# A change to a kernel

A Trainium2 kernel in raw Bass. Each change is traced through the code before it is run; then its result is given, and at the end why.

## The inputs

From the reference program:

~~~python
kernel_name = 'mk_adaln_ffn_d2_seqx_r8_b5ac9a'
~~~

The reference program's inputs, by name, type and shape:

~~~text
x: float32 [32, 32, 256]
itok_B_0_7: int32 [32]
fside_8xS_0: float32 [8, 32]
itok_B_1_198: int32 [32]
L0_cond_weights: float32 [8, 32, 32]
L0_ffn_w1: float32 [1024, 256]
L0_ffn_b1: float32 [1024]
L0_ffn_w2: float32 [256, 1024]
L0_ffn_b2: float32 [256]
L1_cond_weights: float32 [200, 32, 32]
L1_ffn_wa: float32 [256, 16]
L1_ffn_rg: float32 [16, 256, 128]
L1_ffn_rgb: float32 [16, 128]
L1_ffn_rw1: float32 [16, 256, 128]
L1_ffn_rb1: float32 [16, 128]
L1_ffn_rw2: float32 [16, 128, 256]
L1_ffn_rb2: float32 [16, 256]
L1_ffn_sg: float32 [2, 256, 128]
L1_ffn_sgb: float32 [2, 128]
L1_ffn_sw1: float32 [2, 256, 128]
L1_ffn_sb1: float32 [2, 128]
L1_ffn_sw2: float32 [2, 128, 256]
L1_ffn_sb2: float32 [2, 256]
~~~

## The kernel

This version passes the check below. Parts that the changes do not touch are left out, as marked.

~~~python
import numpy as np
import concourse.bass as bass
from concourse import mybir
from contextlib import ExitStack
P = 128
B, C, D = 32, 32, 256
NT = B * C // P
BT = P // C
KD = D // P
F1 = 1024
KF = F1 // P
E, SH, TOPK = 16, 2, 2
F = 128
N0, N1 = 8, 200
EPS_RMS, EPS_Q, QMAX = 1e-6, 1e-5, 127.0
MAGIC = 1.5 * 2.0 ** 23
NS = (B * C * TOPK + E * (P - 1)) // P
RING = 4
WCOLS = 3 * D
DO = 2 * D
def gate_at(k):
    return 2 * F * k
def up_at(k):
    return 2 * F * k + F
def adaln_moe(nc, x, idx, table0, table1, w1t, b1, w2t, b2, wa, wshared, bshared, wrouted, brouted, bdown, out):
    f32, bf16, i32, u32 = mybir.dt.float32, mybir.dt.bfloat16, mybir.dt.int32, mybir.dt.uint32
    ALU, ACT, AX = mybir.AluOpType, mybir.ActivationFunctionType, mybir.AxisListType
    ctx = ExitStack()
    with ctx:
        def sb(name, shape, dt=f32):
            return ctx.enter_context(nc.sbuf_tensor(name, shape, dt))
        def ps(name, shape, dt=f32):
            return ctx.enter_context(nc.psum_tensor(name, shape, dt))
        def sem(name):
            return ctx.enter_context(nc.semaphore(name))
        def sems(name, n):
            return [sem(f"{name}{i}") for i in range(n)]
        slot_in = nc.dram_tensor("slot_in", [NS * P, D], f32).ap()
        slot_out = nc.dram_tensor("slot_out", [NS * P, D], f32).ap()
        idx_sb = sb("idx_sb", [P, 2, B], i32)
        pidx = sb("pidx", [P, 1], i32)
        cidx = sb("cidx", [P, 1], i32)
        rowidx = sb("rowidx", [P, 2, NT], i32)
        cond0 = sb("cond0", [P, NT, C + 1])
        cond1 = sb("cond1", [P, NT, C])
        blk0 = sb("blk0", [P, NT, P])
        blk1 = sb("blk1", [P, NT, P])
        blkmask = sb("blkmask", [P, BT])
        x_sb = sb("x_sb", [P, NT, D])
        xb_sb = sb("xb_sb", [P, NT, D])
        x1_sb = sb("x1_sb", [P, NT, D])
        y_sb = sb("y_sb", [P, NT, D])
        yT_sb = sb("yT_sb", [P, KD, NT, P])
        raw = sb("raw", [P, 2 * KD * F1])
        w1_sb = raw[:, 0:KD * F1].rearrange("p (k o) -> p k o", k=KD)
        w2_sb = raw[:, KD * F1:].rearrange("p (k o) -> p k o", k=KF)
        brow = raw[:, :].rearrange("p (e n) -> p e n", e=E)
        w1s = sb("w1s", [P, KD, F1], bf16)
# ... lines 59 to 64 left out
        bdown_sb = sb("bdown_sb", [E + SH, D])
        ones_f = sb("ones_f", [P, P])
        ones_b = sb("ones_b", [P, P], bf16)
        before_b = sb("before_b", [P, P], bf16)
        ident_f = sb("ident_f", [P, P])
        ident_b = sb("ident_b", [P, P], bf16)
        zeros = sb("zeros", [P, 1, D])
        h0 = sb("h0", [P, NT, D])
        junk = sb("junk", [P, F1])
        junk0 = sb("junk0", [P, 2, D])
        st = [sb(f"stats{n}", [P, 8, NT]) for n in range(2)]
        halfneg = sb("halfneg", [P, NT])
        arena = sb("arena", [P, (NT + 4) * F1])
# ... lines 78 to 81 left out
        picked = arena[:, 0:NT * TOPK * D].rearrange("p (g n) -> p g n", g=NT)
# ... lines 83 to 88 left out
        topf = sb("topf", [P, NT, TOPK])
# ... lines 90 to 103 left out
        first = sb("first", [P, E])
# ... lines 105 to 109 left out
        slot = sb("slot", [P, NT, TOPK], i32)
        past = sb("past", [P, NS, E])
        texf = sb("texf", [P, NS])
        tex = sb("tex", [P, NS], i32)
        wsh = sb("wsh", [P, SH, WCOLS])
        bsh = sb("bsh", [P, 2, SH])
        shg = sb("shg", [P, 2, 4 * P])
        shy = sb("shy", [P, SH, NT * P])
        base = x1_sb
        xr = x_sb[:, 0:RING, :]
        xrT = sb("xrT", [P, 2, KD, P])
        gub = sb("gub", [P, 2, 2 * F])
        gl = sb("gl", [P, 2, F])
        yr = sb("yr", [P, 2, F])
        yrT = sb("yrT", [P, 2, P])
        bt = sb("bt", [P, RING, 2 * F])
        rr = x_sb[:, RING:2 * RING, :]
        res = h0
        SS, AMAX, VAR, RINV, LIM, INV, SCALE, DEQ = range(8)
        S = [ps(f"S{i}", [P, 512]) for i in range(2)]
        T = [ps(f"T{i}", [P, 512]) for i in range(2)]
        M = [ps(f"M{i}", [P, 1024]) for i in range(2)]
        def T_f(i, n):
            return T[i][:, 0:n * P].rearrange("p (k m) -> p k m", m=P)
        def group(names):
            return (sem(n) for n in names.split())
        d_idx, d_x, d_w1, d_w2, d_b, d_bx, d_wa, d_wsh, d_zero, d_brow = group("d_idx d_x d_w1 d_w2 d_b d_bx d_wa d_wsh d_zero d_brow")
        d_cond0 = sems("d_cond0_", NT)
        d_cond1, d_scatter, d_out = group("d_cond1 d_scatter d_out")
        d_we, d_xr, d_rr = sems("d_we", E), sems("d_xr", RING), sems("d_rr", RING)
        d_pick = sems("d_pick", NT)
        p_const, p_pow, p_blk1, p_xb, p_own, p_bias = group("p_const p_pow p_blk1 p_xb p_own p_bias")
        v_own, v_zero, v_row, v_blk0, v_abs, v_mean, v_h0, v_max0, v_var, v_scale = group(
            "v_own v_zero v_row v_blk0 v_abs v_mean v_h0 v_max0 v_var v_scale")
        v_turned, v_pre, v_max1, v_x1, v_chosen, v_comb, v_slot, v_tex = group(
            "v_turned v_pre v_max1 v_x1 v_chosen v_comb v_slot v_tex")
        v_shy, v_base, v_xrT, v_gub, v_yr, v_res = group("v_shy v_base v_xrT v_gub v_yr v_res")
        a_sign, a_sq0, a_rq0, a_gelu, a_sq1, a_rq1, a_y, a_aff, a_shg, a_gl, a_yrT, a_rr = group(
            "a_sign a_sq0 a_rq0 a_gelu a_sq1 a_rq1 a_y a_aff a_shg a_gl a_yrT a_rr")
        t_mean, t_c0, t_turn, t_mm1, t_mm2, t_c1, t_logit, t_rank, t_tot = group(
            "t_mean t_c0 t_turn t_mm1 t_mm2 t_c1 t_logit t_rank t_tot")
        t_sh, t_base, t_xr, t_gu, t_yr, t_dn = group("t_sh t_base t_xr t_gu t_yr t_dn")
        HALF = NT // 2
        LAG_UP, LAG_GELU, LAG_MAX, LAG_Q1, LAG_TURN, LAG_DOWN, LAG_C1, LAG_YT, LAG_LOGIT = 1, 2, 3, 7, 8, 9, 10, 11, 12
        STEPS = NT + LAG_LOGIT
        def at(i, lag):
            return i - lag if 0 <= i - lag < NT else None
        turns = {}
        for i in range(STEPS):
# ... lines 159 to 165 left out
        def _(sp):
            sp.dma_start(idx_sb[:, :, :], idx.partition_broadcast(P)).then_inc(d_idx, 16)
            sp.dma_start(w1_sb, w1t.rearrange("(k p) o -> p k o", p=P)).then_inc(d_w1, 16)
            sp.wait_ge(d_cond0[HALF - 1], 16)
            sp.dma_start(w2_sb, w2t.rearrange("(k p) o -> p k o", p=P)).then_inc(d_w2, 16)
            sp.dma_start(b1_sb[:, :], b1.partition_broadcast(P)).then_inc(d_b, 16)
            sp.dma_start(wa_sb[:, :, :], wa.rearrange("(k p) e -> p k e", p=P)).then_inc(d_wa, 16)
            sp.dma_start(bdown_sb[:, :], bdown).then_inc(d_wa, 16)
            for e in range(SH):
                sp.dma_start(wsh[:, e, :], wshared[e]).then_inc(d_wsh, 16)
            sp.dma_start(bsh[:, :, :], bshared).then_inc(d_wsh, 16)
            sp.wait_ge(v_zero, 1)
            sp.wait_ge(t_c0, NT)
            sp.dma_start(slot_in.rearrange("(t p) d -> p t d", p=P),
                         zeros[:, :, :].to_broadcast([P, NS, D])).then_inc(d_zero, 16)
            sp.wait_ge(a_sign, 2)
            sp.wait_ge(v_abs, 2)
            sp.dma_start(brow, brouted.partition_broadcast(P)).then_inc(d_brow, 16)
            for e in range(E):
                last = ((e + 1) * WCOLS - 1) // F1
                sp.wait_ge(a_rq1, min(last + 1, NT))
                if last >= NT:
                    sp.wait_ge(a_gelu, NT)
                if last >= NT + 2:
                    sp.wait_ge(t_turn, turns["q1b", NT - 1] + 1)
                sp.dma_start(wres[:, e, :], wrouted[e]).then_inc(d_we[e], 16)
            def load(t, s, n):
                if n:
                    sp.wait_ge(t_xr, t - RING + 1)
                sp.dma_start(xr[:, s, :], slot_in[bass.ds(t * P, P), :]).then_inc(d_xr[s], 16)
            def store(t, s):
                sp.wait_ge(a_rr, t + 1)
                sp.dma_start(slot_out[bass.ds(t * P, P), :], rr[:, s, :]).then_inc(d_rr[s], 16)
            sp.wait_ge(d_scatter, 16 * NT * TOPK)
            for t in range(RING):
                load(t, t, 0)
            for i in range(NS + 3):
                if i + RING < NS:
                    load(i + RING, i % RING, i // RING + 1)
                if 0 <= (t := i - 3) < NS:
                    store(t, t % RING)
            for g in range(NT):
                sp.wait_ge(v_res, g + 1)
                sp.dma_start(out[g * P:(g + 1) * P, :], res[:, g, :]).then_inc(d_out, 16)
            sp.wait_ge(d_out, 16 * NT)
        @block.gpsimd
        def _(pool):
            nc.gpsimd.iota(pidx[:, :], [[0, 1]], base=0, channel_multiplier=1).then_inc(p_const, 1)
            own = 0
            def made(ins):
                nonlocal own
                own += 1
                ins.then_inc(p_own, 1)
                pool.wait_ge(p_own, own)
            made(nc.gpsimd.memset(blkmask[:, :], 1.0))
            made(nc.gpsimd.affine_select(out=blkmask[:, :], in_=blkmask[:, :], pattern=[[-C, BT]], compare_op=ALU.is_ge,
                                         fill=0.0, base=0, channel_multiplier=1))
            nc.gpsimd.affine_select(out=blkmask[:, :], in_=blkmask[:, :], pattern=[[C, BT]], compare_op=ALU.is_ge,
                                    fill=0.0, base=C - 1, channel_multiplier=-1).then_inc(p_const, 1)
            pool.wait_ge(v_row, 1)
            for g in range(NT):
                nc.gpsimd.indirect_dma_start(cond0[:, g, :], None, table0,
                                             bass.IndirectOffsetOnAxis(ap=rowidx[:, 0, g:g + 1], axis=0)).then_inc(d_cond0[g], 16)
            made(nc.gpsimd.memset(ident_f[:, :], 0.0))
            nc.gpsimd.affine_select(out=ident_f[:, :], in_=ident_f[:, :], pattern=[[-1, P]], compare_op=ALU.not_equal,
                                    fill=1.0, base=0, channel_multiplier=1).then_inc(p_const, 1)
            nc.gpsimd.memset(halfneg[:, :], -0.5).then_inc(p_const, 1)
            def inverse_root(layer, half):
                c = slice(half * HALF, (half + 1) * HALF)
                pool.wait_ge(v_var, 2 * layer + half + 1)
                nc.gpsimd.tensor_tensor(st[layer][:, RINV, c], st[layer][:, VAR, c], halfneg[:, c], ALU.pow).then_inc(p_pow, 1)
            for g in range(NT):
                nc.gpsimd.indirect_dma_start(cond1[:, g, :], None, table1,
                                             bass.IndirectOffsetOnAxis(ap=rowidx[:, 1, g:g + 1], axis=0)).then_inc(d_cond1, 16)
            pool.wait_ge(p_const, 4)
            inverse_root(0, 0)
            inverse_root(0, 1)
            made(nc.gpsimd.memset(before_b[:, :], 0.0))
            nc.gpsimd.affine_select(out=before_b[:, :], in_=before_b[:, :], pattern=[[-1, P]], compare_op=ALU.is_ge,
                                    fill=1.0, base=0, channel_multiplier=1).then_inc(p_const, 1)
            made(nc.gpsimd.memset(lower[:, :, :], 0.0))
            nc.gpsimd.affine_select(out=lower[:, :, :], in_=lower[:, :, :], pattern=[[-1, E], [1, E]], compare_op=ALU.is_ge,
                                    fill=1.0, base=0, channel_multiplier=0).then_inc(p_const, 1)
            nc.gpsimd.iota(eidx[:, :], [[1, E]], base=0, channel_multiplier=0,
                           allow_small_or_imprecise_dtypes=True).then_inc(p_const, 1)
            nc.gpsimd.iota(tidx[:, :], [[1, NS]], base=0, channel_multiplier=0,
                           allow_small_or_imprecise_dtypes=True).then_inc(p_const, 1)
            nc.gpsimd.iota(full[:, :], [[P, NT]], base=0, channel_multiplier=0,
                           allow_small_or_imprecise_dtypes=True).then_inc(p_const, 1)
            nc.gpsimd.memset(comb[:, :, E:E + SH], 1.0).then_inc(p_const, 1)
            pool.wait_ge(d_cond1, 16 * NT)
            for g in range(NT):
                nc.gpsimd.tensor_tensor(blk1[:, g, :].rearrange("p (q c) -> p q c", q=BT),
                                        cond1[:, g, :].unsqueeze(1).to_broadcast([P, BT, C]),
                                        blkmask[:, :].unsqueeze(2).to_broadcast([P, BT, C]), ALU.mult).then_inc(p_blk1, 1)
            pool.wait_ge(d_x, 32)
            pool.wait_ge(d_bx, 16)
            for g in range(NT):
                nc.gpsimd.tensor_tensor(xb_sb[:, g, :], x_sb[:, g, :], b2_sb[:, :], ALU.add).then_inc(p_xb, 1)
                if g == HALF - 1:
                    inverse_root(1, 0)
            inverse_root(1, 1)
            pool.wait_ge(v_slot, 1)
            pool.wait_ge(a_y, NT)
            pool.wait_ge(d_zero, 16)
            for g in range(NT):
                for k in range(TOPK):
                    nc.gpsimd.indirect_dma_start(slot_in, bass.IndirectOffsetOnAxis(ap=slot[:, g, k:k + 1], axis=0),
                                                 y_sb[:, g, :], None).then_inc(d_scatter, 16)
            pool.wait_ge(v_tex, 1)
            pool.wait_ge(d_brow, 16)
            for t in range(NS):
                if t % 8 == 0:
                    exs = nc.values_load_multi_w_load_instructions(
                        tex[0:1, t:min(t + 8, NS)], engines=[mybir.EngineType.Pool], min_val=0, max_val=E - 1,
                        skip_runtime_bounds_check_because="the routing keeps it below the number of experts")[1]
                e = exs[t % 8]
                if t >= RING:
                    pool.wait_ge(v_gub, t - RING + 1)
                nc.gpsimd.tensor_copy(bt[:, t % RING, :], brow[:, bass.ds(e, 1), :].rearrange("p a n -> p (a n)")).then_inc(p_bias, 1)
            for s in range(RING):
                pool.wait_ge(d_rr[s], 16 * len(range(s, NS, RING)))
            for g in range(NT):
                for k in range(TOPK):
                    nc.gpsimd.indirect_dma_start(picked[:, g, k * D:(k + 1) * D], None, slot_out,
                                                 bass.IndirectOffsetOnAxis(ap=slot[:, g, k:k + 1], axis=0)).then_inc(d_pick[g], 16)
        @block.scalar
        def _(act):
            act.dma_start(x_sb[:, 0:HALF, :], x[0:HALF * P].rearrange("(g p) d -> p g d", p=P)).then_inc(d_x, 16)
            act.dma_start(x_sb[:, HALF:NT, :], x[HALF * P:].rearrange("(g p) d -> p g d", p=P)).then_inc(d_x, 16)
            act.dma_start(b2_sb[:, :], b2.partition_broadcast(P)).then_inc(d_bx, 16)
            act.wait_ge(d_w1, 16)
            nc.scalar.activation(w1s[:, :, :], w1_sb, ACT.Sign).then_inc(a_sign, 1)
            def square0(g):
                act.wait_ge(v_h0, g + 1)
                if g >= 2:
                    act.wait_ge(a_sq0, g - 1)
                nc.scalar.activation(junk0[:, g % 2, :], h0[:, g, :], ACT.Square, accum_out=st[0][:, SS, g:g + 1]).then_inc(a_sq0, 1)
            def round0(g):
                act.wait_ge(v_scale, g // HALF + 1)
                if g >= 2:
                    act.wait_ge(t_turn, turns["q0", g - 2] + 1)
                nc.scalar.activation(rq0[:, g % 2, :], h0[:, g, :], ACT.Copy, bias=MAGIC,
                                     scale=st[0][:, SCALE, g:g + 1]).then_inc(a_rq0, 1)
# ... lines 310 to 312 left out
            for i in range(STEPS):
                if (g := at(i, LAG_GELU)) is not None:
                    act.wait_ge(v_pre, g + 1)
                    nc.scalar.activation(hid[:, g, :], pre[:, g % 2, :], ACT.Gelu).then_inc(a_gelu, 1)
                    act.wait_ge(a_gelu, g + 1)
                    nc.scalar.activation(junk[:, :], hid[:, g, :], ACT.Square, accum_out=st[1][:, SS, g:g + 1]).then_inc(a_sq1, 1)
                if (g := at(i, LAG_C1)) is not None:
                    act.wait_ge(t_c1, g + 1)
                    nc.scalar.activation(y_sb[:, g, :], S[1][:, 0:D], ACT.Copy).then_inc(a_y, 1)
                if (g := at(i, LAG_Q1)) is not None:
                    act.wait_ge(v_scale, g // HALF + 3)
                    if g >= 2:
                        act.wait_ge(t_turn, turns["q1b", g - 2] + 1)
                    nc.scalar.activation(rq[:, g % 2, :], hid[:, g, :], ACT.Copy, bias=MAGIC,
                                         scale=st[1][:, SCALE, g:g + 1]).then_inc(a_rq1, 1)
# ... lines 328 to 331 left out
                if i == 0:
                    act.wait_ge(d_w2, 16)
                    nc.scalar.activation(w2s[:, :, :], w2_sb, ACT.Sign).then_inc(a_sign, 1)
            act.wait_ge(t_logit, NT)
            nc.scalar.activation(aff[:, :, :], M[0][:, 0:NT * E].rearrange("p (g e) -> p g e", e=E), ACT.Sigmoid).then_inc(a_aff, 1)
            act.wait_ge(d_wsh, 16 * (SH + 1))
            for n in range(2 * SH):
                act.wait_ge(t_sh, n + 1)
                if n >= 2:
                    act.wait_ge(v_shy, n - 1)
                nc.scalar.activation(shg[:, n % 2, :], M[1 - n % 2][:, 0:4 * P], ACT.Gelu,
                                     bias=bsh[:, 0, n % SH:n % SH + 1]).then_inc(a_shg, 1)
            def gate(t, b, first):
                act.wait_ge(v_gub, t + 1)
                if not first:
                    act.wait_ge(v_yr, t - 1)
                nc.scalar.activation(gl[:, b, :], gub[:, b, 0:F], ACT.Gelu).then_inc(a_gl, 1)
            def turned(t, b, first):
                act.wait_ge(t_yr, t + 1)
                if not first:
                    act.wait_ge(t_dn, t - 1)
                nc.scalar.activation(yrT[:, b, :], M[1][:, b * 512:b * 512 + P], ACT.Copy).then_inc(a_yrT, 1)
            def rows(t, b, s, n):
                act.wait_ge(t_dn, t + 1)
                if n:
                    act.wait_ge(d_rr[s], 16 * n)
                nc.scalar.activation(rr[:, s, :], S[b][:, 0:D], ACT.Copy).then_inc(a_rr, 1)
            for i in range(NS + 3):
                if 0 <= (t := i - 3) < NS:
# ... lines 361 to 366 left out
        def _(dve):
            own = 0
            def then(ins):
                nonlocal own
                own += 1
                ins.then_inc(v_own, 1)
                dve.wait_ge(v_own, own)
            dve.wait_ge(p_const, 1)
            then(nc.vector.tensor_scalar(cidx[:, :], pidx[:, :], C - 1, None, ALU.bitwise_and))
            nc.vector.memset(zeros[:, :, :], 0.0).then_inc(v_zero, 1)
            nc.vector.memset(ones_b[:, :], 1.0)
            nc.vector.memset(ones_f[:, :], 1.0).then_inc(v_zero, 1)
            dve.wait_ge(d_idx, 16)
            for b in range(BT):
                r = slice(b * C, (b + 1) * C)
                last = nc.vector.tensor_scalar(rowidx[r, :, :], idx_sb[r, :, :].rearrange("p l (g b) -> p l g b", b=BT)[:, :, :, b],
                                               float(C), cidx[r, :], ALU.mult, ALU.add)
            last.then_inc(v_row, 1)
            dve.wait_ge(p_const, 2)
            def block0(g):
                dve.wait_ge(d_cond0[g], 16)
                nc.vector.tensor_tensor(blk0[:, g, :].rearrange("p (q c) -> p q c", q=BT),
                                        cond0[:, g, 0:C].unsqueeze(1).to_broadcast([P, BT, C]),
                                        blkmask[:, :].unsqueeze(2).to_broadcast([P, BT, C]), ALU.mult).then_inc(v_blk0, 1)
            def stats0(g):
                dve.wait_ge(t_c0, g + 1)
                nc.vector.tensor_scalar(h0[:, g, :], S[g % 2][:, 0:D], cond0[:, g, C:C + 1], None, ALU.add).then_inc(v_h0, 1)
                dve.wait_ge(v_h0, g + 1)
                nc.vector.tensor_reduce(st[0][:, AMAX, g:g + 1], h0[:, g, :], AX.X, ALU.max, apply_absolute_value=True).then_inc(v_max0, 1)
            def abs_sum(n, w, d):
                dve.wait_ge(d, 16)
                nc.vector.tensor_reduce(wabs[:, n:n + 1], w, AX.XY, ALU.add, apply_absolute_value=True).then_inc(v_abs, 1)
            def mean(n):
                dve.wait_ge(t_mean, n + 1)
                nc.vector.tensor_scalar(wmean[:, n:n + 1], (M[0], S[1])[n][:, n:n + 1], 1.0 / (D * F1), None, ALU.mult).then_inc(v_mean, 1)
                dve.wait_ge(v_mean, n + 1)
# ... lines 403 to 415 left out
            def turned(kind, g, dst, n, rounded):
                u = turns[kind, g]
                dve.wait_ge(t_turn, u + 1)
                if rounded:
                    nc.vector.tensor_scalar(dst, T_f(u % 2, n), -MAGIC, None, ALU.add).then_inc(v_turned, 1)
                else:
                    nc.vector.tensor_copy(dst, T_f(u % 2, n)).then_inc(v_turned, 1)
# ... lines 423 to 434 left out
            for i in range(STEPS):
# ... lines 436 to 455 left out
                if (g := at(i, LAG_UP)) is not None:
# ... lines 457 to 459 left out
                    nc.vector.scalar_tensor_tensor(pre[:, g % 2, :], M[g % 2][:, :], st[0][:, DEQ, g:g + 1], b1_sb[:, :],
                                                   ALU.mult, ALU.add).then_inc(v_pre, 1)
                if (g := at(i, LAG_DOWN)) is not None:
                    dve.wait_ge(t_mm2, g + 1)
                    dve.wait_ge(p_xb, g + 1)
                    nc.vector.scalar_tensor_tensor(x1_sb[:, g, :], S[0][:, 0:D], st[1][:, DEQ, g:g + 1], xb_sb[:, g, :],
                                                   ALU.mult, ALU.add).then_inc(v_x1, 1)
                if (g := at(i, LAG_YT)) is not None:
                    turned("y", g, yT_sb[:, :, g, :], KD, False)
# ... lines 469 to 472 left out
                last = nc.vector.max(top[:, g, :], aff[:, g, :])
            then(last)
            for g in range(NT):
                last = nc.vector.max_index(topi[:, g, :], top[:, g, :], aff[:, g, :])
            then(last)
            then(nc.vector.tensor_copy(topf[:, :, :], topi[:, :, 0:TOPK]))
            dve.wait_ge(p_const, 10)
            then(nc.vector.tensor_tensor(oneh[:, :, :, :], topf[:, :, :].unsqueeze(3).to_broadcast([P, NT, TOPK, E]),
                                         eidx[:, :].unsqueeze(1).unsqueeze(1).to_broadcast([P, NT, TOPK, E]), ALU.is_equal))
            nc.vector.tensor_tensor(chosen[:, :, :], oneh[:, :, 0, :], oneh[:, :, 1, :], ALU.add).then_inc(v_chosen, 1)
            then(nc.vector.tensor_tensor(psum2[:, :], top[:, :, 0], top[:, :, 1], ALU.add))
            then(nc.vector.reciprocal(psum2[:, :], psum2[:, :]))
            then(nc.vector.tensor_tensor(prob[:, :, :], top[:, :, 0:TOPK], psum2[:, :].unsqueeze(2).to_broadcast([P, NT, TOPK]), ALU.mult))
            then(nc.vector.tensor_tensor(onep[:, :, :, :], oneh[:, :, :, :], prob[:, :, :].unsqueeze(3).to_broadcast([P, NT, TOPK, E]), ALU.mult))
            nc.vector.tensor_tensor(comb[:, :, 0:E], onep[:, :, 0, :], onep[:, :, 1, :], ALU.add).then_inc(v_comb, 1)
            dve.wait_ge(t_tot, 1)
            then(nc.vector.tensor_tensor(more[:, :, :], S[1][:, P:P + E].unsqueeze(2).to_broadcast([P, E, NT]),
# ... lines 490 to 498 left out
            then(nc.vector.tensor_reduce(slotf[:, :, :], placed[:, :, :, :], AX.X, ALU.add))
            nc.vector.tensor_copy(slot[:, :, :], slotf[:, :, :]).then_inc(v_slot, 1)
            then(nc.vector.tensor_tensor(endt[:, :], first[:, :], ntile[:, :], ALU.add))
            then(nc.vector.tensor_tensor(past[:, :, :], endt[:, :].unsqueeze(1).to_broadcast([P, NS, E]),
                                         tidx[:, :].unsqueeze(2).to_broadcast([P, NS, E]), ALU.is_le))
            then(nc.vector.tensor_reduce(texf[:, :], past[:, :, :], AX.X, ALU.add))
            nc.vector.tensor_scalar(tex[:, :], texf[:, :], E - 1.0, None, ALU.min).then_inc(v_tex, 1)
            for h in range(2):
                u = turns["comb", h]
                dve.wait_ge(t_turn, u + 1)
                nc.vector.tensor_copy(combT[:, h * 4:(h + 1) * 4, :], T_f(u % 2, 4)[0:E + SH]).then_inc(v_turned, 1)
            for n in range(2 * SH):
                dve.wait_ge(a_shg, n + 1)
                nc.vector.scalar_tensor_tensor(shy[:, n % SH, (n // SH) * 4 * P:(n // SH + 1) * 4 * P], M[1 - n % 2][:, 4 * P:8 * P],
                                               bsh[:, 1, n % SH:n % SH + 1], shg[:, n % 2, :], ALU.add, ALU.mult).then_inc(v_shy, 1)
            for g in range(NT):
                then(nc.vector.tensor_tensor(base[:, g, :], x1_sb[:, g, :], y_sb[:, g, :], ALU.add))
                dve.wait_ge(t_base, g + 1)
                nc.vector.tensor_tensor(base[:, g, :], base[:, g, :], S[g % 2][:, 0:D], ALU.add).then_inc(v_base, 1)
            def rows_turned(t, b, first):
                dve.wait_ge(t_xr, t + 1)
                if not first:
                    dve.wait_ge(t_gu, t - 1)
                nc.vector.tensor_copy(xrT[:, b, :, :], T_f(b, KD)).then_inc(v_xrT, 1)
            def biased(t, b, s, first):
                dve.wait_ge(t_gu, t + 1)
                dve.wait_ge(p_bias, t + 1)
                if not first:
                    dve.wait_ge(a_gl, t - 1)
                nc.vector.tensor_tensor(gub[:, b, :], M[0][:, b * 512:b * 512 + 2 * F], bt[:, s, :], ALU.add).then_inc(v_gub, 1)
            def gated(t, b, first):
                dve.wait_ge(a_gl, t + 1)
                if not first:
                    dve.wait_ge(t_yr, t - 1)
                nc.vector.tensor_tensor(yr[:, b, :], gub[:, b, F:2 * F], gl[:, b, :], ALU.mult).then_inc(v_yr, 1)
            for i in range(-1, NS + 1):
                if 0 <= (t := i + 1) < NS:
                    rows_turned(t, t % 2, t < 2)
                if 0 <= (t := i - 1) < NS:
                    gated(t, t % 2, t < 2)
                if 0 <= (t := i) < NS:
                    biased(t, t % 2, t % RING, t < 2)
            for g in range(NT):
                dve.wait_ge(d_pick[g], 32)
                then(nc.vector.scalar_tensor_tensor(base[:, g, :], picked[:, g, 0:D], prob[:, g, 0:1], base[:, g, :], ALU.mult, ALU.add))
                nc.vector.scalar_tensor_tensor(res[:, g, :], picked[:, g, D:2 * D], prob[:, g, 1:2], base[:, g, :],
                                               ALU.mult, ALU.add).then_inc(v_res, 1)
        @block.tensor
        def _(pe):
            def mm(o, l, r, start=True, stop=True):
                return nc.tensor.matmul(o, l, r, start=start, stop=stop)
            def turn(kind, g, blocks, rows=P):
                u = turns[kind, g]
                if u >= 2:
                    pe.wait_ge(v_turned, u - 1)
                for k, b in enumerate(blocks):
                    last = nc.tensor.transpose(T_f(u % 2, len(blocks))[0:rows, k, :], b, ident_f[:, :])
                last.then_inc(t_turn, 1)
            def mean(n):
                pe.wait_ge(v_abs, n + 1)
                mm((M[0], S[1])[n][:, n:n + 1], ones_f[:, :], wabs[:, n:n + 1]).then_inc(t_mean, 1)
            def condition0(g):
                pe.wait_ge(v_blk0, g + 1)
                if g >= 2:
                    pe.wait_ge(v_h0, g - 1)
                mm(S[g % 2][:, 0:D], blk0[:, g, :], x_sb[:, g, :]).then_inc(t_c0, 1)
            pe.wait_ge(v_zero, 2)
            mean(0)
            pe.wait_ge(d_x, 32)
            for g in range(HALF):
                condition0(g)
            pe.wait_ge(p_const, 3)
            pe.wait_ge(a_sign, 1)
            for i in range(STEPS):
# ... lines 573 to 577 left out
                if i == HALF:
                    pe.wait_ge(v_h0, NT)
                    mean(1)
                if (g := at(i, LAG_UP)) is not None:
# ... lines 582 to 584 left out
                    if g == 0:
                        pe.wait_ge(v_mean, 1)
                    for n in range(2):
                        for k in range(KD):
# ... lines 589 to 614 left out
                if (g := at(i, LAG_LOGIT)) is not None:
                    pe.wait_ge(v_turned, turns["y", g] + 1)
                    pe.wait_ge(v_pre, NT)
                    pe.wait_ge(d_wa, 32)
                    for k in range(KD):
                        last = mm(M[0][:, g * E:(g + 1) * E], yT_sb[:, k, g, :], wa_sb[:, k, :], k == 0, k == KD - 1)
                    last.then_inc(t_logit, 1)
            pe.wait_ge(d_wsh, 16 * (SH + 1))
            def shared(n):
                e, h = n % SH, n // SH
                if n >= 2:
                    pe.wait_ge(v_shy, n - 1)
                elif n == 1:
                    pe.wait_ge(a_aff, 1)
                for o, at_ in ((0, gate_at), (4 * P, up_at)):
                    for k in range(KD):
                        last = mm(M[1 - n % 2][:, o:o + 4 * P], wsh[:, e, at_(k):at_(k) + F],
                                  yT_sb[:, k, 4 * h:4 * h + 4, :], k == 0, k == KD - 1)
                last.then_inc(t_sh, 1)
            shared(0)
            shared(1)
            pe.wait_ge(v_chosen, 1)
            pe.wait_ge(a_y, NT)
            pe.wait_ge(p_const, 10)
            mm(S[1][:, 0:NT * E], before_b[:, :], chosen[:, :, :], True, False)
            for s in range(1, NT):
                last = mm(S[1][:, s * E:NT * E], ones_b[:, :], chosen[:, 0:NT - s, :], False, s == NT - 1)
            last.then_inc(t_rank, 1)
            for g in range(NT):
                last = mm(S[1][:, P:P + E], ones_b[:, :], chosen[:, g, :], g == 0, g == NT - 1)
# ... lines 645 to 650 left out
            pe.wait_ge(v_turned, turns["comb", 1] + 1)
            pe.wait_ge(v_shy, 4)
            for g in range(NT):
                if g >= 2:
                    pe.wait_ge(v_base, g - 1)
                else:
                    pe.wait_ge(v_slot, 1)
# ... lines 658 to 661 left out
            def turn_rows(t, b, s, n, first):
                pe.wait_ge(d_xr[s], 16 * (n + 1))
                if not first:
                    pe.wait_ge(v_xrT, t - 1)
                for k in range(KD):
                    last = nc.tensor.transpose(T_f(b, KD)[:, k, :], xr[:, s, k * P:(k + 1) * P], ident_f[:, :])
                last.then_inc(t_xr, 1)
            def experts(t, n):
                return nc.values_load_multi_w_load_instructions(
                    tex[0:1, t:t + n], engines=[mybir.EngineType.PE], min_val=0, max_val=E - 1,
                    skip_runtime_bounds_check_because="the routing keeps it below the number of experts")[1]
            def up(t, b, e, first):
                pe.wait_ge(v_xrT, t + 1)
                if not first:
                    pe.wait_ge(v_gub, t - 1)
                for k in range(KD):
                    last = mm(M[0][:, b * 512:b * 512 + 2 * F], xrT[:, b, k, :],
                              wres[:, bass.ds(e, 1), gate_at(k):gate_at(k) + 2 * F].rearrange("p a n -> p (a n)"), k == 0, k == KD - 1)
                last.then_inc(t_gu, 1)
            def turn_gated(t, b, first):
                pe.wait_ge(v_yr, t + 1)
                if not first:
                    pe.wait_ge(a_yrT, t - 1)
                nc.tensor.transpose(M[1][:, b * 512:b * 512 + P], yr[:, b, :], ident_f[:, :]).then_inc(t_yr, 1)
            def down(t, b, e, first):
                pe.wait_ge(a_yrT, t + 1)
                if not first:
                    pe.wait_ge(a_rr, t - 1)
                mm(S[b][:, 0:D], yrT[:, b, :], wres[:, bass.ds(e, 1), DO:DO + D].rearrange("p a n -> p (a n)")).then_inc(t_dn, 1)
# ... lines 691 to 708 left out
def pack_experts(g, u, d):
    n = g.shape[0]
    gu = np.stack([w.reshape(n, KD, P, F) for w in (g, u)], axis=3)
    return np.concatenate([gu.transpose(0, 2, 1, 3, 4).reshape(n, P, 2 * KD * F), d], axis=2)
def kernel(**inputs):
# ... lines 714 to 734 left out
    args = [nc.dram_tensor(k, a.shape, mybir.dt.from_np(a.dtype), kind="ExternalInput").ap() for k, a in arrays.items()]
    out = nc.dram_tensor("out", [B * C, D], mybir.dt.float32, kind="ExternalOutput").ap()
# ... lines 737 to 740 left out
~~~

## The check

Each version is built for the chip and then run in the instruction-level simulator with its race detector on. The run must end, and the outputs must be finite and agree with the reference within bounds. A version can fail by a data race, a semaphore race, a deadlock, NaN or inf, wrong values, a read of memory that it has not written, or a refusal by the build. The simulator fills memory that was never written with NaN and refuses most reads of bytes that still belong to an earlier tile. The race detector takes semaphore waits and drains, with what follows from them, as order. Queue order serves between TensorE's matmuls and transposes, except in the row-tile case below; on another engine it does not order a compute instruction's write after an earlier compute instruction's read, whatever the distance. It also counts as data races, when nothing orders them, two engines on one PSUM bank and 32-partition quadrant, reads included; two matmuls from different row tiles of one tiling mode into one bank and quadrant; and two Pool instructions in which different Q7 cores both read or both write the same 16 partitions, the cores being counted from each operand's start partition. A wait on an engine's compute instruction covers its earlier compute instructions. Most reads of SBUF or PSUM bytes last written under another tensor's name are refused, padding included.

## Change 1, to the kernel above

~~~diff
--- before.py
+++ after.py
@@ -18,6 +18,7 @@
 RING = 4
 WCOLS = 3 * D
 DO = 2 * D
+SECOND, PLACE, ROW = D, D + 1, D + 2
 def gate_at(k):
     return 2 * F * k
 def up_at(k):
@@ -35,8 +36,8 @@
             return ctx.enter_context(nc.semaphore(name))
         def sems(name, n):
             return [sem(f"{name}{i}") for i in range(n)]
-        slot_in = nc.dram_tensor("slot_in", [NS * P, D], f32).ap()
-        slot_out = nc.dram_tensor("slot_out", [NS * P, D], f32).ap()
+        slot_in = nc.dram_tensor("slot_in", [NS * P, ROW], f32).ap()
+        token_out = nc.dram_tensor("token_out", [NT * P * TOPK + NS * P, D], f32).ap()
         idx_sb = sb("idx_sb", [P, 2, B], i32)
         pidx = sb("pidx", [P, 1], i32)
         cidx = sb("cidx", [P, 1], i32)
@@ -49,7 +50,7 @@
         x_sb = sb("x_sb", [P, NT, D])
         xb_sb = sb("xb_sb", [P, NT, D])
         x1_sb = sb("x1_sb", [P, NT, D])
-        y_sb = sb("y_sb", [P, NT, D])
+        y_sb = sb("y_sb", [P, NT, ROW])
         yT_sb = sb("yT_sb", [P, KD, NT, P])
         raw = sb("raw", [P, 2 * KD * F1])
         w1_sb = raw[:, 0:KD * F1].rearrange("p (k o) -> p k o", k=KD)
@@ -68,7 +69,8 @@
         before_b = sb("before_b", [P, P], bf16)
         ident_f = sb("ident_f", [P, P])
         ident_b = sb("ident_b", [P, P], bf16)
-        zeros = sb("zeros", [P, 1, D])
+        empty = sb("empty", [P, 1, D + 1])
+        spare = sb("spare", [P, NS])
         h0 = sb("h0", [P, NT, D])
         junk = sb("junk", [P, F1])
         junk0 = sb("junk0", [P, 2, D])
@@ -116,14 +118,14 @@
         shg = sb("shg", [P, 2, 4 * P])
         shy = sb("shy", [P, SH, NT * P])
         base = x1_sb
-        xr = x_sb[:, 0:RING, :]
+        xr = sb("xr", [P, RING, ROW])
+        dest = sb("dest", [P, NS], i32)
         xrT = sb("xrT", [P, 2, KD, P])
         gub = sb("gub", [P, 2, 2 * F])
         gl = sb("gl", [P, 2, F])
         yr = sb("yr", [P, 2, F])
         yrT = sb("yrT", [P, 2, P])
-        bt = sb("bt", [P, RING, 2 * F])
-        rr = x_sb[:, RING:2 * RING, :]
+        rr = x_sb[:, 0:RING, :]
         res = h0
         SS, AMAX, VAR, RINV, LIM, INV, SCALE, DEQ = range(8)
         S = [ps(f"S{i}", [P, 512]) for i in range(2)]
@@ -133,22 +135,23 @@
             return T[i][:, 0:n * P].rearrange("p (k m) -> p k m", m=P)
         def group(names):
             return (sem(n) for n in names.split())
-        d_idx, d_x, d_w1, d_w2, d_b, d_bx, d_wa, d_wsh, d_zero, d_brow = group("d_idx d_x d_w1 d_w2 d_b d_bx d_wa d_wsh d_zero d_brow")
+        d_idx, d_x, d_w1, d_w2, d_b, d_bx, d_wa, d_wsh, d_empty, d_brow = group("d_idx d_x d_w1 d_w2 d_b d_bx d_wa d_wsh d_empty d_brow")
         d_cond0 = sems("d_cond0_", NT)
         d_cond1, d_scatter, d_out = group("d_cond1 d_scatter d_out")
         d_we, d_xr, d_rr = sems("d_we", E), sems("d_xr", RING), sems("d_rr", RING)
         d_pick = sems("d_pick", NT)
-        p_const, p_pow, p_blk1, p_xb, p_own, p_bias = group("p_const p_pow p_blk1 p_xb p_own p_bias")
-        v_own, v_zero, v_row, v_blk0, v_abs, v_mean, v_h0, v_max0, v_var, v_scale = group(
-            "v_own v_zero v_row v_blk0 v_abs v_mean v_h0 v_max0 v_var v_scale")
+        p_const, p_pow, p_blk1, p_xb, p_own = group("p_const p_pow p_blk1 p_xb p_own")
+        v_own, v_empty, v_row, v_blk0, v_abs, v_mean, v_h0, v_max0, v_var, v_scale = group(
+            "v_own v_empty v_row v_blk0 v_abs v_mean v_h0 v_max0 v_var v_scale")
         v_turned, v_pre, v_max1, v_x1, v_chosen, v_comb, v_slot, v_tex = group(
             "v_turned v_pre v_max1 v_x1 v_chosen v_comb v_slot v_tex")
-        v_shy, v_base, v_xrT, v_gub, v_yr, v_res = group("v_shy v_base v_xrT v_gub v_yr v_res")
+        v_shy, v_base, v_xrT, v_dest, v_gub, v_yr, v_res = group("v_shy v_base v_xrT v_dest v_gub v_yr v_res")
         a_sign, a_sq0, a_rq0, a_gelu, a_sq1, a_rq1, a_y, a_aff, a_shg, a_gl, a_yrT, a_rr = group(
             "a_sign a_sq0 a_rq0 a_gelu a_sq1 a_rq1 a_y a_aff a_shg a_gl a_yrT a_rr")
         t_mean, t_c0, t_turn, t_mm1, t_mm2, t_c1, t_logit, t_rank, t_tot = group(
             "t_mean t_c0 t_turn t_mm1 t_mm2 t_c1 t_logit t_rank t_tot")
         t_sh, t_base, t_xr, t_gu, t_yr, t_dn = group("t_sh t_base t_xr t_gu t_yr t_dn")
+        P_SPARE, P_ALL = 11, 12
         HALF = NT // 2
         LAG_UP, LAG_GELU, LAG_MAX, LAG_Q1, LAG_TURN, LAG_DOWN, LAG_C1, LAG_YT, LAG_LOGIT = 1, 2, 3, 7, 8, 9, 10, 11, 12
         STEPS = NT + LAG_LOGIT
@@ -174,10 +177,13 @@
             for e in range(SH):
                 sp.dma_start(wsh[:, e, :], wshared[e]).then_inc(d_wsh, 16)
             sp.dma_start(bsh[:, :, :], bshared).then_inc(d_wsh, 16)
-            sp.wait_ge(v_zero, 1)
+            sp.wait_ge(v_empty, 1)
             sp.wait_ge(t_c0, NT)
-            sp.dma_start(slot_in.rearrange("(t p) d -> p t d", p=P),
-                         zeros[:, :, :].to_broadcast([P, NS, D])).then_inc(d_zero, 16)
+            slots = slot_in.rearrange("(t p) d -> p t d", p=P)
+            sp.dma_start(slots[:, :, 0:D + 1], empty[:, :, :].to_broadcast([P, NS, D + 1])).then_inc(d_empty, 16)
+            sp.wait_ge(p_const, P_SPARE)
+            sp.dma_start(slots[:, :, PLACE:ROW], spare[:, :].unsqueeze(2),
+                         allow_slow_non_contiguous=True).then_inc(d_empty, 16)
             sp.wait_ge(a_sign, 2)
             sp.wait_ge(v_abs, 2)
             sp.dma_start(brow, brouted.partition_broadcast(P)).then_inc(d_brow, 16)
@@ -192,18 +198,16 @@
             def load(t, s, n):
                 if n:
                     sp.wait_ge(t_xr, t - RING + 1)
+                    sp.wait_ge(v_dest, t - RING + 1)
                 sp.dma_start(xr[:, s, :], slot_in[bass.ds(t * P, P), :]).then_inc(d_xr[s], 16)
-            def store(t, s):
-                sp.wait_ge(a_rr, t + 1)
-                sp.dma_start(slot_out[bass.ds(t * P, P), :], rr[:, s, :]).then_inc(d_rr[s], 16)
             sp.wait_ge(d_scatter, 16 * NT * TOPK)
-            for t in range(RING):
-                load(t, t, 0)
-            for i in range(NS + 3):
-                if i + RING < NS:
-                    load(i + RING, i % RING, i // RING + 1)
-                if 0 <= (t := i - 3) < NS:
-                    store(t, t % RING)
+            for t in range(NS):
+                load(t, t % RING, t // RING)
+            for s in range(RING):
+                sp.wait_ge(d_rr[s], 16 * len(range(s, NS, RING)))
+            for g in range(NT):
+                sp.dma_start(picked[:, g, :], token_out[g * P * TOPK:(g + 1) * P * TOPK, :].rearrange("(p k) d -> p (k d)", k=TOPK)
+                             ).then_inc(d_pick[g], 16)
             for g in range(NT):
                 sp.wait_ge(v_res, g + 1)
                 sp.dma_start(out[g * P:(g + 1) * P, :], res[:, g, :]).then_inc(d_out, 16)
@@ -252,6 +256,10 @@
                            allow_small_or_imprecise_dtypes=True).then_inc(p_const, 1)
             nc.gpsimd.iota(full[:, :], [[P, NT]], base=0, channel_multiplier=0,
                            allow_small_or_imprecise_dtypes=True).then_inc(p_const, 1)
+            nc.gpsimd.iota(y_sb[:, :, PLACE], [[TOPK * P, NT]], base=0, channel_multiplier=TOPK,
+                           allow_small_or_imprecise_dtypes=True).then_inc(p_const, 1)
+            nc.gpsimd.iota(spare[:, :], [[P, NS]], base=TOPK * P * NT, channel_multiplier=1,
+                           allow_small_or_imprecise_dtypes=True).then_inc(p_const, 1)
             nc.gpsimd.memset(comb[:, :, E:E + SH], 1.0).then_inc(p_const, 1)
             pool.wait_ge(d_cond1, 16 * NT)
             for g in range(NT):
@@ -267,28 +275,18 @@
             inverse_root(1, 1)
             pool.wait_ge(v_slot, 1)
             pool.wait_ge(a_y, NT)
-            pool.wait_ge(d_zero, 16)
+            pool.wait_ge(d_empty, 32)
             for g in range(NT):
                 for k in range(TOPK):
                     nc.gpsimd.indirect_dma_start(slot_in, bass.IndirectOffsetOnAxis(ap=slot[:, g, k:k + 1], axis=0),
                                                  y_sb[:, g, :], None).then_inc(d_scatter, 16)
-            pool.wait_ge(v_tex, 1)
-            pool.wait_ge(d_brow, 16)
+            def send(t, s):
+                pool.wait_ge(a_rr, t + 1)
+                pool.wait_ge(v_dest, t + 1)
+                nc.gpsimd.indirect_dma_start(token_out, bass.IndirectOffsetOnAxis(ap=dest[:, t:t + 1], axis=0),
+                                             rr[:, s, :], None).then_inc(d_rr[s], 16)
             for t in range(NS):
-                if t % 8 == 0:
-                    exs = nc.values_load_multi_w_load_instructions(
-                        tex[0:1, t:min(t + 8, NS)], engines=[mybir.EngineType.Pool], min_val=0, max_val=E - 1,
-                        skip_runtime_bounds_check_because="the routing keeps it below the number of experts")[1]
-                e = exs[t % 8]
-                if t >= RING:
-                    pool.wait_ge(v_gub, t - RING + 1)
-                nc.gpsimd.tensor_copy(bt[:, t % RING, :], brow[:, bass.ds(e, 1), :].rearrange("p a n -> p (a n)")).then_inc(p_bias, 1)
-            for s in range(RING):
-                pool.wait_ge(d_rr[s], 16 * len(range(s, NS, RING)))
-            for g in range(NT):
-                for k in range(TOPK):
-                    nc.gpsimd.indirect_dma_start(picked[:, g, k * D:(k + 1) * D], None, slot_out,
-                                                 bass.IndirectOffsetOnAxis(ap=slot[:, g, k:k + 1], axis=0)).then_inc(d_pick[g], 16)
+                send(t, t % RING)
         @block.scalar
         def _(act):
             act.dma_start(x_sb[:, 0:HALF, :], x[0:HALF * P].rearrange("(g p) d -> p g d", p=P)).then_inc(d_x, 16)
@@ -318,7 +316,7 @@
                     nc.scalar.activation(junk[:, :], hid[:, g, :], ACT.Square, accum_out=st[1][:, SS, g:g + 1]).then_inc(a_sq1, 1)
                 if (g := at(i, LAG_C1)) is not None:
                     act.wait_ge(t_c1, g + 1)
-                    nc.scalar.activation(y_sb[:, g, :], S[1][:, 0:D], ACT.Copy).then_inc(a_y, 1)
+                    nc.scalar.activation(y_sb[:, g, 0:D], S[1][:, 0:D], ACT.Copy).then_inc(a_y, 1)
                 if (g := at(i, LAG_Q1)) is not None:
                     act.wait_ge(v_scale, g // HALF + 3)
                     if g >= 2:
@@ -373,9 +371,10 @@
                 dve.wait_ge(v_own, own)
             dve.wait_ge(p_const, 1)
             then(nc.vector.tensor_scalar(cidx[:, :], pidx[:, :], C - 1, None, ALU.bitwise_and))
-            nc.vector.memset(zeros[:, :, :], 0.0).then_inc(v_zero, 1)
+            nc.vector.memset(empty[:, :, 0:D], 0.0)
+            nc.vector.memset(empty[:, :, D:], -1.0).then_inc(v_empty, 1)
             nc.vector.memset(ones_b[:, :], 1.0)
-            nc.vector.memset(ones_f[:, :], 1.0).then_inc(v_zero, 1)
+            nc.vector.memset(ones_f[:, :], 1.0).then_inc(v_empty, 1)
             dve.wait_ge(d_idx, 16)
             for b in range(BT):
                 r = slice(b * C, (b + 1) * C)
@@ -476,7 +475,8 @@
                 last = nc.vector.max_index(topi[:, g, :], top[:, g, :], aff[:, g, :])
             then(last)
             then(nc.vector.tensor_copy(topf[:, :, :], topi[:, :, 0:TOPK]))
-            dve.wait_ge(p_const, 10)
+            then(nc.vector.tensor_copy(y_sb[:, :, SECOND], topf[:, :, 1]))
+            dve.wait_ge(p_const, P_ALL)
             then(nc.vector.tensor_tensor(oneh[:, :, :, :], topf[:, :, :].unsqueeze(3).to_broadcast([P, NT, TOPK, E]),
                                          eidx[:, :].unsqueeze(1).unsqueeze(1).to_broadcast([P, NT, TOPK, E]), ALU.is_equal))
             nc.vector.tensor_tensor(chosen[:, :, :], oneh[:, :, 0, :], oneh[:, :, 1, :], ALU.add).then_inc(v_chosen, 1)
@@ -512,32 +512,44 @@
                 nc.vector.scalar_tensor_tensor(shy[:, n % SH, (n // SH) * 4 * P:(n // SH + 1) * 4 * P], M[1 - n % 2][:, 4 * P:8 * P],
                                                bsh[:, 1, n % SH:n % SH + 1], shg[:, n % 2, :], ALU.add, ALU.mult).then_inc(v_shy, 1)
             for g in range(NT):
-                then(nc.vector.tensor_tensor(base[:, g, :], x1_sb[:, g, :], y_sb[:, g, :], ALU.add))
+                then(nc.vector.tensor_tensor(base[:, g, :], x1_sb[:, g, :], y_sb[:, g, 0:D], ALU.add))
                 dve.wait_ge(t_base, g + 1)
                 nc.vector.tensor_tensor(base[:, g, :], base[:, g, :], S[g % 2][:, 0:D], ALU.add).then_inc(v_base, 1)
-            def rows_turned(t, b, first):
+            def experts(t, n):
+                return nc.values_load_multi_w_load_instructions(
+                    tex[0:1, t:t + n], engines=[mybir.EngineType.DVE], min_val=0, max_val=E - 1,
+                    skip_runtime_bounds_check_because="the routing keeps it below the number of experts")[1]
+            def rows_turned(t, b, s, first):
                 dve.wait_ge(t_xr, t + 1)
                 if not first:
                     dve.wait_ge(t_gu, t - 1)
                 nc.vector.tensor_copy(xrT[:, b, :, :], T_f(b, KD)).then_inc(v_xrT, 1)
-            def biased(t, b, s, first):
+                nc.vector.scalar_tensor_tensor(dest[:, bass.ds(t, 1)], xr[:, s, SECOND:PLACE], texf[:, bass.ds(t, 1)],
+                                               xr[:, s, PLACE:ROW], ALU.is_equal, ALU.add).then_inc(v_dest, 1)
+            def biased(t, b, e, first):
                 dve.wait_ge(t_gu, t + 1)
-                dve.wait_ge(p_bias, t + 1)
                 if not first:
                     dve.wait_ge(a_gl, t - 1)
-                nc.vector.tensor_tensor(gub[:, b, :], M[0][:, b * 512:b * 512 + 2 * F], bt[:, s, :], ALU.add).then_inc(v_gub, 1)
+                nc.vector.tensor_tensor(gub[:, b, :], M[0][:, b * 512:b * 512 + 2 * F],
+                                        brow[:, bass.ds(e, 1), :].rearrange("p a n -> p (a n)"), ALU.add).then_inc(v_gub, 1)
             def gated(t, b, first):
                 dve.wait_ge(a_gl, t + 1)
                 if not first:
                     dve.wait_ge(t_yr, t - 1)
                 nc.vector.tensor_tensor(yr[:, b, :], gub[:, b, F:2 * F], gl[:, b, :], ALU.mult).then_inc(v_yr, 1)
+            dve.wait_ge(d_brow, 16)
+            ex = {}
+            dve.wait_ge(v_tex, 1)
             for i in range(-1, NS + 1):
+                if 0 <= i < NS and i % 8 == 0:
+                    n = min(8, NS - i)
+                    ex.update(zip(range(i, i + n), experts(i, n)))
                 if 0 <= (t := i + 1) < NS:
-                    rows_turned(t, t % 2, t < 2)
+                    rows_turned(t, t % 2, t % RING, t < 2)
                 if 0 <= (t := i - 1) < NS:
                     gated(t, t % 2, t < 2)
                 if 0 <= (t := i) < NS:
-                    biased(t, t % 2, t % RING, t < 2)
+                    biased(t, t % 2, ex.pop(t), t < 2)
             for g in range(NT):
                 dve.wait_ge(d_pick[g], 32)
                 then(nc.vector.scalar_tensor_tensor(base[:, g, :], picked[:, g, 0:D], prob[:, g, 0:1], base[:, g, :], ALU.mult, ALU.add))
@@ -562,7 +574,7 @@
                 if g >= 2:
                     pe.wait_ge(v_h0, g - 1)
                 mm(S[g % 2][:, 0:D], blk0[:, g, :], x_sb[:, g, :]).then_inc(t_c0, 1)
-            pe.wait_ge(v_zero, 2)
+            pe.wait_ge(v_empty, 2)
             mean(0)
             pe.wait_ge(d_x, 32)
             for g in range(HALF):
@@ -635,7 +647,7 @@
             shared(1)
             pe.wait_ge(v_chosen, 1)
             pe.wait_ge(a_y, NT)
-            pe.wait_ge(p_const, 10)
+            pe.wait_ge(p_const, P_ALL)
             mm(S[1][:, 0:NT * E], before_b[:, :], chosen[:, :, :], True, False)
             for s in range(1, NT):
                 last = mm(S[1][:, s * E:NT * E], ones_b[:, :], chosen[:, 0:NT - s, :], False, s == NT - 1)
~~~

### Trace

1. Hunks in order.
   - Constants SECOND=256, PLACE=257, ROW=258.
   - `slot_in` widens to 258 columns; `slot_out` gives way to `token_out`.
   - `y_sb` widens to ROW.
   - `zeros` becomes `empty` [P,1,257]; `spare` [P,NS] is new.
   - `xr` becomes its own tensor and `dest` is new; `bt` goes and `rr` moves to `x_sb[:, 0:RING]`.
   - Semaphores: `d_zero`→`d_empty`, `v_zero`→`v_empty`, `p_bias` gone, `v_dest` new, P_SPARE=11, P_ALL=12.
   - SP: two fills of `slot_in`; `load` also waits on `v_dest`; stores go; SP waits `d_rr` and loads `picked` with one DMA per g.
   - Pool: two iotas; `d_empty` 32; the bias copies and the gather go; `send` scatters `rr` to `token_out`.
   - ACT: writes `y_sb[:, g, 0:D]`.
   - DVE: fills `empty`, copies SECOND, waits P_ALL, computes `dest`, and reads `brow` directly with a register index.
   - PE: renamed waits and P_ALL.

2. Counts on `p_const`. Pool's order is pidx 1, blkmask 2, ident_f 3, halfneg 4, before_b 5, lower 6, eidx 7, tidx 8, full 9, y_sb iota 10, spare 11, comb 12. So `p_const >= 11` covers `spare` and the place column, and 12 covers everything. Does SP's wait for 11 stall a chain? Pool gets there after `inverse_root(0, 1)`, which needs `v_var` 2. That rests on h0, hence on `t_c0`, which SP has already waited for, and nothing SP issues later feeds it as far as the printed lines show. It closes.

3. Filling `slot_in`. The first DMA writes columns 0..256 and the second column 257, so they are disjoint. Each adds 16 to `d_empty`, and Pool waits for 32, the full sum of both. `empty` has two memsets, with the increment on the second; a wait on an engine's compute instruction covers its earlier compute instructions. `v_empty` gets 1 there and 2 at `ones_f`, matching SP's 1 and PE's 2.

4. Scatter of `y_sb[:, g, :]`, 258 columns. Columns 0..255 come from ACT (`a_y` NT). Column 256 comes from DVE's copy of `topf[:, :, 1]`, which precedes `v_slot`. Column 257 comes from Pool's iota. Is the iota's landing ordered before the DMA on the same queue? Pool waits `d_empty` 32, whose second half SP issued after `p_const >= 11`, so it is. The PE's reads of `y_sb` for the turns are in left-out lines.

5. Values of `dest`. NS = (2048+2032)//128 = 31. A token at (g,p) has place 256g+2p; comparing its second expert with `texf[t]` adds 0 or 1, so rows 0..2047 are covered once each. A padding row carries SECOND −1, which no `texf` value 0..16 equals, and place 2048+128t+p, whose maximum is 2048+3967 = 6015. `token_out` has 2048+3968 = 6016 rows. In bounds and unique.

6. `xr` ring. For t=0..3, `load` waits only on `d_scatter`. For t=4 it waits `t_xr` 1 and `v_dest` 1, covering both readers of slot 0; for t=30, slot 2, it waits 27 of each. DVE reads `xr[:, s, ...]` after `t_xr` t+1, and PE waited on `d_xr[s]` before that transpose. `texf` was finished under `then`. It closes.

7. `rr` ring. ACT's `rows` writes `rr[:, s, :]` after `t_dn`, and for n>0 after `d_rr[s]` 16n. `send` waits `a_rr` t+1 and `v_dest` t+1, then adds 16 to `d_rr[s]`. The call arguments of `rows` are in left-out lines; the semaphore's increments per slot remain one per tile. Old readers of these `x_sb` bytes are condition0 and the Pool add; DVE waited on `p_xb`, long before the routed phase. Closed.

8. `brow` on DVE. The removed Pool block carried the waits on `v_tex` and `d_brow`; DVE now has `dve.wait_ge(d_brow, 16)` and `dve.wait_ge(v_tex, 1)` before the register loads. The experts are loaded at i=0, 8, 16, 24 (the last with n=7) and popped once each. The operands of `biased` are one PSUM and one SBUF tensor, legal for VectorE. Space: `xr` adds 4128 bytes, `bt` frees 4096, and the small tensors add a few hundred; little growth.

9. The `picked` load. Bytes 0..4095 columns of `arena` also hold `wres`. SP waits `d_rr` for all slots: 16·8, 16·8, 16·8, 16·7. Pool waited on `a_rr` and ACT on `t_dn` before each send, so PE's reads are over. The rearrange gives 128 rows of 512 floats, matching `picked[:, g, :]`. DMA from SP needs no cast here.

10. The consumer of that load. How high does `d_pick[g]` go? Formerly each g had two gathers (`for k in range(TOPK)`), each `.then_inc(d_pick[g], 16)`, total 32. The new SP loop issues one DMA per g with `.then_inc(d_pick[g], 16)`. The Trainium skill's DMA page says a DMA's completion amounts to 16 when all data landed, so one DMA leaves 16. The Pool gathers that also raised it are removed. DVE's line stands unchanged at the end of its hunk: `dve.wait_ge(d_pick[g], 32)`.
   For g=0 the value stops at 16 and DVE never passes. No `v_res` follows, so SP stands at `sp.wait_ge(v_res, 1)`. Nothing else printed increments `d_pick`, and the semaphores are one per g, so g=1's increment cannot supply the missing 16.

11. Weighing. The fills, the `dest` arithmetic, the rings and the `brow` reads hold on the printed lines. The wait for 32 against a single 16 stalls on every schedule, after the routed phase and before any output row is stored. No earlier race or refusal was found. The forecast is a hang with DVE at `d_pick[0]` and SP at `v_res`.

Verdict before the run: it deadlocks (chance of passing: 3 in 100).

### Result

The version deadlocked.

~~~text
DeadlockException: Deadlock detected!
simulate(): machine quiescent with 17 timeline(s) still parked — deadlock:
  core 0 I-1882: parked on SemWait { wait: SyncWait { sync_type: semaphore, id: 145, ant_name: Some("d_pick0"), wait_mode: sem_ge_imm, wait_value: Some(32), wait_reg: None }, receive_overhead_ns: 7 }
  core 0 I-210: parked on SemWait { wait: SyncWait { sync_type: semaphore, id: 182, ant_name: Some("v_res"), wait_mode: sem_ge_imm, wait_value: Some(1), wait_reg: None }, receive_overhead_ns: 0 }
  core 0 I-3460: parked on SemWait { wait: SyncWait { sync_type: semaphore, id: 97, ant_name: Some("barrier_Pool_Activation_PE_DVE_SP_release"), wait_mode: sem_ge_imm, wait_value: Some(1), wait_reg: None }, receive_overhead_ns: 4 }
[cut]
~~~

## Trying a fix

Step 10 found this fault. The message's I-1882, parked on `d_pick0` for 32, is the wait named there, and I-210, parked on `v_res` for 1, is the output loop behind it. One DMA per semaphore supplies 16, so the consumer's count has to become 16.

~~~diff
--- before.py
+++ after.py
@@ -552,5 +552,5 @@
                     biased(t, t % 2, ex.pop(t), t < 2)
             for g in range(NT):
-                dve.wait_ge(d_pick[g], 32)
+                dve.wait_ge(d_pick[g], 16)
                 then(nc.vector.scalar_tensor_tensor(base[:, g, :], picked[:, g, 0:D], prob[:, g, 0:1], base[:, g, :], ALU.mult, ALU.add))
                 nc.vector.scalar_tensor_tensor(res[:, g, :], picked[:, g, D:2 * D], prob[:, g, 1:2], base[:, g, :],
~~~

Each `d_pick[g]` receives exactly 16 from the one DMA that fills both halves of `picked[:, g, :]`, so waiting for 16 still covers all the data, and `v_res` can then rise. The patch adds no space and no access. What remains is a fault the hang could hide in the final sums, or a race or wrong value resting on left-out lines; steps 5 to 9 make that unlikely. Chance of passing: 90 in 100.

The patched version passed the check.

The run shows that each `d_pick[g]` reaches 16 and that no second fault shows in the check; that it goes no higher follows from the one DMA per `g` in the printed code. The patched version was not run on a chip. The patch cures the fault, since the wait still covers the whole load of `picked[:, g, :]`, and gives up no overlap and no part of the change. Splitting that load into two DMAs per `g`, each adding 16, would have served the old wait instead.

## Why change 1 failed

The deciding rule is that a wait for at least a count passes only if the increments to the semaphore reach that count. DVE asks for 32, and the code here adds one DMA's worth, 16. The Trainium skill's page "DMA: Bandwidth & Descriptors" says that the full 16 means all data landed, so waiting for one DMA's total is a true completion wait. Before the change, the two Pool gathers per `g` under `for k in range(TOPK)` made up the sum that DVE asked for.

A chip would stall too: the wait can never be satisfied there either, and the Trainium skill's page "Debugging Trainium Hangs" names an unsatisfiable semaphore wait as a cause of hangs (not run).

The trace in hindsight. The forecast before the first run was right, and by the real cause: step 10 decided it. Recounted and holding: 12 increments of `p_const`, NS = 31, 6016 rows in `token_out`, `d_rr` sums over 8, 8, 8 and 7 tiles, 4128 bytes for `xr` against 4096 for `bt`.

Step 9's claim that `arena` also holds `wres` rests on left-out lines, as do the PE reads of `y_sb` in step 4 and the arguments of `rows` in step 7. The patched version, which differs from the failing one only in this wait, passed, so none of these places fails the check.

To carry over. When a change alters how many DMAs or instructions raise a semaphore, or by how much, recount the increments it receives and compare the total with every wait on it, including those on engines whose lines the diff leaves unchanged.
